# A change to a kernel

A Trainium2 kernel in raw Bass. Each change is traced through the code before it is run; then its result is given, and at the end why.

## The inputs

From the reference program:

~~~python
kernel_name = 'mk_decoder_preln_d2_seqx_r4_7cac3d'
~~~

The reference program's inputs, by name, type and shape:

~~~text
x: float32 [2, 1024, 256]
ctx_1024: float32 [2, 77, 256]
fside_BxSxS2_0: float32 [2, 1024, 77]
L0_attn_in_proj_w: float32 [1024, 256]
L0_attn_conv_w: float32 [512, 1, 4]
L0_attn_conv_b: float32 [512]
L0_attn_x_proj_w: float32 [48, 512]
L0_attn_dt_proj_w: float32 [512, 16]
L0_attn_dt_proj_b: float32 [512]
L0_attn_A_log: float32 [512, 16]
L0_attn_D: float32 [512]
L0_attn_out_proj_w: float32 [256, 512]
L0_xattn_Wq: float32 [256, 256]
L0_xattn_bq: float32 [256]
L0_xattn_Wk: float32 [256, 256]
L0_xattn_bk: float32 [256]
L0_xattn_Wv: float32 [256, 256]
L0_xattn_bv: float32 [256]
L0_xattn_Wo: float32 [256, 256]
L0_xattn_bo: float32 [256]
L0_xattn_distance_scaling: float32 []
L0_ffn_wg: float32 [256, 8]
L0_ffn_w1: float32 [8, 256, 1024]
L0_ffn_w2: float32 [8, 1024, 256]
L1_attn_ln1_g: float32 [256]
L1_attn_ln1_b: float32 [256]
L1_attn_ln2_g: float32 [256]
L1_attn_ln2_b: float32 [256]
L1_attn_ln3_g: float32 [256]
L1_attn_ln3_b: float32 [256]
L1_attn_w_pot: float32 [256, 2]
L1_attn_b_pot: float32 [2]
L1_attn_w_bk: float32 [2, 256]
L1_attn_b_bk: float32 [256]
L1_attn_w_qkv: float32 [256, 1536]
L1_attn_b_qkv: float32 [1536]
L1_attn_w_out: float32 [512, 256]
L1_attn_b_out: float32 [256]
L1_attn_w_ff1: float32 [256, 1024]
L1_attn_b_ff1: float32 [1024]
L1_attn_w_ff2: float32 [1024, 256]
L1_attn_b_ff2: float32 [256]
L1_xattn_Wq: float32 [256, 256]
L1_xattn_bq: float32 [256]
L1_xattn_Wk: float32 [256, 256]
L1_xattn_bk: float32 [256]
L1_xattn_Wv: float32 [256, 256]
L1_xattn_bv: float32 [256]
L1_xattn_Wo: float32 [256, 256]
L1_xattn_bo: float32 [256]
L1_ffn_gate_w: float32 [8, 256]
L1_ffn_w1: float32 [8, 1024, 256]
L1_ffn_w2: float32 [8, 256, 1024]
L1_ffn_w3: float32 [8, 1024, 256]
~~~

## The kernel

This version passes the check below. Parts that the changes do not touch are left out, as marked.

~~~python
from contextlib import ExitStack
import concourse.bass as bass
from concourse import mybir
from concourse.bass import ds
ALU = mybir.AluOpType
ACT = mybir.ActivationFunctionType
F32 = mybir.dt.float32
BF16 = mybir.dt.bfloat16
F32R = mybir.dt.float32r
U32 = mybir.dt.uint32
AX_X = mybir.AxisListType.X
P = 128
# ... lines 13 to 20 left out
        self.eng, self.sem, self.n, self.base, self.k = eng, sem, 0, None, 0
# ... lines 22 to 45 left out
        sem = g.semaphores(name + "_")
# ... lines 47 to 196 left out
        sem = g.semaphores("m_")
# ... lines 198 to 751 left out
FIRST = 9
PW = 2 * SK
G4 = 4
def attention(g, a, pre, sparse):
    nc = g.nc
    ps, PS = g.ps, g.PS
    with ExitStack() as ctx:
        sb = lambda n, s, dt=F32: ctx.enter_context(nc.sbuf_tensor(pre + n, s, dt))
        sem = g.semaphores(pre)
# ... lines 761 to 813 left out
        kept = FIRST if sparse else NT
# ... lines 815 to 821 left out
        with nc.Block() as block:
# ... lines 823 to 902 left out
            def _(pe):
# ... lines 904 to 954 left out
                def weigh_values(i):
# ... lines 956 to 958 left out
                    if before >= kept:
                        pe.wait_ge(x_ready, before - kept + 1)
# ... lines 961 to 972 left out
                def project(i):
# ... lines 974 to 978 left out
                    if i < kept:
                        pe.matmul(out, g.ident[:, :], g.X[:, i, :], start=True, stop=False)
                    for h in range(2):
                        ins = pe.matmul(out, OT[:, i % 2, h * P:(h + 1) * P], wo[:, h, :],
                                        start=(h == 0 and i >= kept), stop=(h == 1))
# ... lines 984 to 1030 left out
            def _(act):
# ... lines 1032 to 1082 left out
                if sparse:
                    for first, last in groups:
                        for n in range(first, last + 2):
# ... lines 1086 to 1089 left out
                            if first <= n - 2 < min(last, kept):
# ... lines 1091 to 1230 left out
        sem = g.semaphores(pre + "r_")
# ... lines 1232 to 1280 left out
def ffn0(g, a):
    nc, PS = g.nc, g.PS
    with ExitStack() as ctx:
        sb = lambda n, s, dt=F32: ctx.enter_context(nc.sbuf_tensor("f0_" + n, s, dt))
        sem = g.semaphores("f0_")
# ... lines 1286 to 1298 left out
        kept = g.XT[:, :, :].rearrange("p k n -> p (k n)").rearrange("p (b d) -> p b d", d=D)
# ... lines 1300 to 1310 left out
        ids_summed, ids_ready, outs_ready, scattered = sem("ids_summed"), sem("ids_ready"), sem("outs_ready"), sem("scattered")
# ... lines 1312 to 1319 left out
        with nc.Block() as block:
            @block.sync
            def _(sp):
# ... lines 1323 to 1348 left out
                sp.wait_ge(scattered, 16 * NB)
# ... lines 1350 to 1355 left out
            def _(pool):
# ... lines 1357 to 1376 left out
                def gather(k):
                    pool.indirect_dma_start(out=kept[:, k, :], out_offset=None, in_=xn_rows,
                                            in_offset=bass.IndirectOffsetOnAxis(ap=slot_row[:, k:k + 1], axis=0),
                                            bounds_check=T, oob_is_err=False).then_inc(rows_in[k], 16)
                def scatter(k):
                    pool.wait_ge(eo_copied, k + 1)
                    pool.indirect_dma_start(out=y_rows, out_offset=bass.IndirectOffsetOnAxis(ap=slot_out[:, k:k + 1], axis=0),
                                            in_=kept[:, k, :], in_offset=None, bounds_check=T + NB * P,
                                            oob_is_err=False).then_inc(scattered, 16)
# ... lines 1386 to 1397 left out
                for e in range(E):
# ... lines 1399 to 1402 left out
                    for k in range(CB * e, CB * (e + 1)):
                        scatter(k)
            @block.tensor
            def _(pe):
# ... lines 1407 to 1423 left out
                def take_rows(e):
                    for s in range(CB):
# ... lines 1426 to 1428 left out
                        for k in range(KD):
                            ins = pe.transpose(PS[s][:, k * P:(k + 1) * P], kept[:, CB * e + s, k * P:(k + 1) * P], g.ident[:, :])
# ... lines 1431 to 1464 left out
            def _(act):
# ... lines 1466 to 1482 left out
                def results(e):
                    for s in range(CB):
                        act.wait_ge(eo_ready, CB * e + s + 1)
                        act.activation(kept[:, CB * e + s, :], PS[5 + s][:, 0:D], ACT.Copy).then_inc(eo_copied, 1)
# ... lines 1487 to 1565 left out
                ch(dve.tensor_tensor(gk[:, :], gate[:, :], keep[:, :], ALU.mult))
                up_banks = (PS[2], PS[3], PS[4], PS[7])
                def rows_low(e):
                    for s in range(CB):
                        dve.wait_ge(dit_ready, CB * e + s + 1)
                        rows = slice(s * P, (s + 1) * P)
                        dve.tensor_tensor(DIT[:, 1, e % 2, :, rows], PS[s][:, 0:D].rearrange("p (k n) -> p k n", k=KD),
                                          DIT[:, 0, e % 2, :, rows].bitcast(F32), ALU.subtract).then_inc(ditl_ready, 1)
                rows_low(0)
                for e in range(E):
                    for f in range(FC):
                        n = FC * e + f
                        dve.wait_ge(hth_ready, n + 1)
                        dve.scalar_tensor_tensor(HT[:, 1, e % 2, f, :], up_banks[n % 4][:, 0:CAP], 0.0,
                                                 HT[:, 0, e % 2, f, :].bitcast(F32), ALU.max, ALU.subtract).then_inc(ht_ready, 1)
                    if e + 1 < E:
                        rows_low(e + 1)
                    if 1 <= e and e + 1 < E:
                        low_down_first(e + 1)
                for t in range(NT):
                    if t % 4 == 0:
                        dve.wait_ge(gathered[t // 4], 16)
                    dve.scalar_tensor_tensor(g.X[:, t, :], XN[:, t, :], gk[:, t:t + 1], g.X[:, t, :], ALU.mult, ALU.add).then_inc(added, 1)
                    g.keep_stats(dve, g.stats, g.X, added, t)
                g.keep_stats(dve, g.stats, g.X, added, NT)
    g.x_stats = g.stats
MB = 2 * T // P + E - 1
KEPT = 16
def ffn1(g, a):
    nc, PS = g.nc, g.PS
    I32 = mybir.dt.int32
    with ExitStack() as ctx:
        sb = lambda n, s, dt=F32: ctx.enter_context(nc.sbuf_tensor("f1_" + n, s, dt))
        sem = g.semaphores("f1_")
        WSZ = 2 * KD * F + FC * D
        PART = WSZ // 3
        W = sb("W", [P, 4 * WSZ], F32R)
        stage = sb("stage", [P, 3, PART])
        XN = sb("XN", [P, NT, D])
        rt = Router(g, ctx, "f1_")
        OH1, OH2, AB, MK, LG = (sb(n, [P, NT, E]) for n in ("OH1", "OH2", "AB", "MK", "LG"))
        m1, m2, low, mult1, mult2, t1 = (sb(n, [P, NT]) for n in ("m1", "m2", "low", "mult1", "mult2", "t1"))
        SL, BK, LW = (sb(n, [P, 2, NT]) for n in ("SL", "BK", "LW"))
        SLI = sb("SLI", [P, 2, NT], I32)
        lane, tile_no, pair_no = sb("lane", [P, P]), sb("tile_no", [P, NT]), sb("pair_no", [P, 2])
        slot_id, unused = sb("slot_id", [P, MB]), sb("unused", [P, MB])
        slot_row = sb("slot_row", [P, MB], I32)
        slot_out = sb("slot_out", [P, MB], U32)
        nb, start, ends = (sb(n, [P, E]) for n in ("nb", "start", "ends"))
        nbi = sb("nbi", [P, E], I32)
        blk = sb("blk", [P, MB])
        cmp = sb("cmp", [P, MB, E])
        tab = sb("tab", [P, 3, MB + 1])
        tabi = sb("tabi", [P, 3, MB + 1], I32)
        zeros = sb("zeros", [P, 2])
        DI = sb("DI", [P, 4, D])
        kept = g.XT[:, :, :].rearrange("p k n -> p (k n)").rearrange("p (b d) -> p b d", d=D)
        DIT = sb("DIT", [P, 2, 2, KD, P], F32R)
        onehots = same_place(nc, "f1_onehots", [P, 2, NT, P + 3 * MB], BF16)
        AH, EQ, BH = onehots[:, :, :, 0:P], onehots[:, :, :, P:P + MB], onehots[:, :, :, P + MB:P + 3 * MB]
        HT = sb("HT", [P, 2, 2, FC, P], F32R)
        SG, HH = (XN[:, 8 * q:8 * q + 8, :].rearrange("p t d -> p (t d)").rearrange("p (u f) -> p u f", f=F) for q in range(2))
        EO = sb("EO", [P, 2, D])
        GR = W[:, 0:2 * NT * D].bitcast(F32).rearrange("p (t q d) -> p t q d", q=2, d=D)
        rows_in = nc.dram_tensor("f1_rows_in", (MB * P, D), F32).ap()
        rows_out = nc.dram_tensor("f1_rows_out", (MB * P, D), F32).ap()
        xn_rows = nc.dram_tensor("f1_xn_rows", (T + 1, D), F32).ap()
        y_rows = nc.dram_tensor("f1_y_rows", (2 * T + 1 + MB * P, D), F32).ap()
        ln = LayerNorm(g, ctx, "f1_ln", g.X, XN, g.XT, PS[0:4], stats=g.x_stats)
        chain, wg_loaded = sem("chain"), sem("wg_loaded")
        w_first, w_loaded = ([sem(f"{n}{i}") for i in range(3)] for n in ("w_first", "w_loaded"))
        zeroed, xn_stored, consts = sem("zeroed"), sem("xn_stored"), sem("consts")
        slots_ready, eq_ready, ah_ready = sem("slots_ready"), sem("eq_ready"), sem("ah_ready")
        bt_ready, bp_ready = sem("bt_ready"), sem("bp_ready")
        ids_summed, ids_ready, scattered = sem("ids_summed"), sem("ids_ready"), sem("scattered")
        first_in = [sem(f"first_in{i}") for i in range(KEPT)]
        spill_in, spill_out, fetched = ([sem(f"{n}{i}") for i in range(4)] for n in ("spill_in", "spill_out", "fetched"))
        slot_free = [sem(f"slot_free{i}") for i in range(MB - 2 - 2 * KEPT)]
        di_loaded = [sem(f"di_loaded{i}") for i in range(4)]
        dtp_ready, dit_ready = sem("dtp_ready"), sem("dit_ready")
        h1_ready, h3_ready, sg_ready, hh_ready = sem("h1_ready"), sem("h3_ready"), sem("sg_ready"), sem("hh_ready")
        htp_ready, ht_ready, eo_ready, eo_copied = sem("htp_ready"), sem("ht_ready"), sem("eo_ready"), sem("eo_copied")
        stored = [sem(f"stored{i}") for i in range(2)]
        gathered = [sem(f"gathered{i}") for i in range(NT // 4)]
        hi_ready, lo_ready, ditl_ready, htl_ready = sem("hi_ready"), sem("lo_ready"), sem("ditl_ready"), sem("htl_ready")
        added, room_free, out_stored = sem("added"), sem("room_free"), sem("out_stored")
        WPARTS = ("f1_w1", "f1_w3", "f1_w2")
        def high_part(p):
            at = (p // 3 % 2) * 2 * WSZ + p % 3 * PART
            return W[:, at:at + PART]
        def low_part(p):
            at = (p // 3 % 2) * 2 * WSZ + WSZ + p % 3 * PART
            return W[:, at:at + PART]
        with nc.Block() as block:
            @block.sync
            def _(sp):
                sp.dma_start(rt.wg[:, :, :], a["f1_wg"]).then_inc(wg_loaded, 16)
                for q in range(3):
                    sp.dma_start(stage[:, q, :], a[WPARTS[q]][0]).then_inc(w_first[q], 16)
                sp.wait_ge(zeroed, 1)
                sp.dma_start(xn_rows[0:1, :].rearrange("a (p c) -> (a p) c", c=2), zeros[:, :]).then_inc(xn_stored, 16)
                for j in range(NT // 4):
                    sp.wait_ge(ln.xn_ready, 4 * (j + 1))
                    sp.dma_start(xn_rows[1 + 4 * j * P:1 + 4 * (j + 1) * P, :].rearrange("(t p) d -> p t d", p=P),
                                 XN[:, 4 * j:4 * j + 4, :]).then_inc(xn_stored, 16)
                for p in range(3, 9):
                    sp.wait_ge(lo_ready, p - 2)
                    sp.dma_start(stage[:, p % 3, :], a[WPARTS[p % 3]][p // 3]).then_inc(w_first[p % 3], 16)
                for n in range(MB - KEPT):
                    k = KEPT + n
                    sp.wait_ge(spill_in[n % 4], 16 * (n // 4 + 1))
                    sp.dma_start(rows_in[k * P:(k + 1) * P, :], DI[:, n % 4, :]).then_inc(spill_out[n % 4], 16)
                LAG = 4
                for n in range(MB - KEPT + LAG):
                    k = KEPT + n
                    if k < MB:
                        if n >= 4:
                            sp.wait_ge(dtp_ready, k - 3)
                        else:
                            sp.wait_ge(spill_out[n], 16 * ((MB - KEPT + 3 - n) // 4))
                        sp.dma_start(DI[:, n % 4, :], rows_in[k * P:(k + 1) * P, :]).then_inc(di_loaded[n % 4], 16)
                    o = k - LAG
                    if KEPT <= o < MB - 2:
                        sp.wait_ge(eo_copied, o + 1)
                        sp.dma_start(rows_out[o * P:(o + 1) * P, :], EO[:, o % 2, :]).then_inc(stored[o % 2], 16)
                for free in slot_free:
                    sp.wait_ge(free, 16)
                sp.wait_ge(scattered, 16 * (MB - len(slot_free)))
                for j in range(NT // 4):
                    sp.dma_start(GR[:, 4 * j:4 * j + 4, :, :],
                                 y_rows[1 + 8 * j * P:1 + 8 * (j + 1) * P, :].rearrange("(t p q) d -> p t q d", p=P, q=2)).then_inc(
                        gathered[j], 16)
                for j in range(NT // 4):
                    sp.wait_ge(added, 8 * (j + 1))
                    sp.dma_start(g.out[:, 4 * j:4 * j + 4, :], g.X[:, 4 * j:4 * j + 4, :]).then_inc(out_stored, 16)
                sp.wait_ge(out_stored, 16 * (NT // 4))
            @block.gpsimd
            def _(pool):
                pool.memset(zeros[:, :], 0.0).then_inc(zeroed, 1)
                rt.pool(pool)
                pool.iota(blk[:, :], pattern=[[1, MB]], base=0, channel_multiplier=0,
                          allow_small_or_imprecise_dtypes=True).then_inc(consts, 1)
                pool.iota(unused[:, :], pattern=[[P, MB]], base=2 * T + 1, channel_multiplier=1,
                          allow_small_or_imprecise_dtypes=True).then_inc(consts, 1)
                pool.iota(lane[:, :], pattern=[[1, P]], base=0, channel_multiplier=0,
                          allow_small_or_imprecise_dtypes=True).then_inc(consts, 1)
                pool.iota(tile_no[:, :], pattern=[[1, NT]], base=0, channel_multiplier=0,
                          allow_small_or_imprecise_dtypes=True).then_inc(consts, 1)
                pool.iota(pair_no[:, :], pattern=[[1, 2]], base=1, channel_multiplier=2,
                          allow_small_or_imprecise_dtypes=True).then_inc(consts, 1)
                def load(p):
                    if p < 3 * E:
                        pool.dma_start(stage[:, p % 3, :], a[WPARTS[p % 3]][p // 3]).then_inc(w_loaded[p % 3], 16)
                def split(e):
                    for q in range(3):
                        p = 3 * e + q
                        hi, lo = high_part(p), low_part(p)
                        if e == 2:
                            pool.wait_ge(w_first[q], 16 * 3)
                        else:
                            pool.wait_ge(w_loaded[q], 16 * (e - 2))
                        pool.tensor_tensor(hi, stage[:, q, :], zeros[:, 0:1].to_broadcast([P, PART]), ALU.add).then_inc(hi_ready, 1)
                        pool.wait_ge(hi_ready, p + 1)
                        pool.tensor_tensor(lo, stage[:, q, :], hi.bitcast(F32), ALU.subtract).then_inc(lo_ready, 1)
                        pool.wait_ge(lo_ready, p + 1)
                        load(p + 3)
                pool.wait_ge(zeroed, 1)
                pool.wait_ge(xn_stored, 16 * (1 + NT // 4))
                pool.wait_ge(ids_ready, 1)
                for k in range(MB):
                    n = k - KEPT
                    if n >= 4:
                        pool.wait_ge(spill_out[n % 4], 16 * (n // 4))
                    pool.indirect_dma_start(out=kept[:, k, :] if n < 0 else DI[:, n % 4, :], out_offset=None, in_=xn_rows,
                                            in_offset=bass.IndirectOffsetOnAxis(ap=slot_row[:, k:k + 1].bitcast(U32), axis=0),
                                            bounds_check=T, oob_is_err=False).then_inc(first_in[k] if n < 0 else spill_in[n % 4], 16)
                pool.wait_ge(slots_ready, 1)
                pool.wait_ge(lo_ready, 6)
                for e in range(2, E):
                    last = pool.value_load(tabi[0:1, 2, e - 2:e - 1], min_val=0, max_val=MB)
                    pool.wait_ge(eo_ready, last + 1)
                    pool.sem_inc(room_free, 1)
                    pool.wait_ge(room_free, e - 1)
                    split(e)
                def scatter(k, rows, done):
                    pool.indirect_dma_start(out=y_rows, out_offset=bass.IndirectOffsetOnAxis(ap=slot_out[:, k:k + 1], axis=0),
                                            in_=rows, in_offset=None, bounds_check=2 * T + MB * P, oob_is_err=False).then_inc(done, 16)
                def fetch_back(n):
                    if n == 0:
                        pool.wait_ge(scattered, 16 * KEPT)
                    if n >= KEPT:
                        pool.wait_ge(slot_free[n - KEPT], 16)
                    pool.wait_ge(stored[n % 2], 16 * (n // 2 + 1))
# ... lines 1759 to 1764 stand in the diff
                    if i < last:
                        fetch_back(i)
                    n = i - 2
                    if n >= 0:
                        pool.wait_ge(fetched[n % 4], 16 * (n // 4 + 1))
                        scatter(KEPT + n, kept[:, n % KEPT, :], slot_free[n] if n < len(slot_free) else scattered)
                for k in range(MB - 2, MB):
                    pool.wait_ge(eo_copied, k + 1)
                    scatter(k, EO[:, k % 2, :], scattered)
            @block.tensor
            def _(pe):
                for n in range(32):
                    pe.transpose(PS[7][:, 0:P], g.ident[:, :], g.ident[:, :])
                for t in range(NT + 2):
                    if t < NT:
                        ln.pe_tile(pe, t)
                    if t == 2:
                        pe.wait_ge(wg_loaded, 16)
                    if t >= 2:
                        rt.pe_logits_tile(pe, ln, t - 2)
                rt.pe_counts(pe)
                for q in range(2):
                    pe.wait_ge(bt_ready, q + 1)
                    pe.wait_ge(bp_ready, q + 1)
                    for t in range(NT):
                        if t % 8 == 0:
                            pe.wait_ge(ah_ready, 2 * q + t // 8 + 1)
                        ins = pe.matmul(PS[7][:, 0:2 * MB], AH[:, q, t, :], BH[:, q, t, :], start=(q == 0 and t == 0),
                                        stop=(q == 1 and t == NT - 1))
                ins.then_inc(ids_summed, 1)
                def take_rows(k):
                    n = k - KEPT
                    if n < 0:
                        pe.wait_ge(first_in[k], 16)
                    else:
                        pe.wait_ge(di_loaded[n % 4], 16 * (n // 4 + 1))
                    rows = kept[:, k, :] if n < 0 else DI[:, n % 4, :]
                    if k >= 1:
                        pe.wait_ge(ditl_ready, k)
                    for kd in range(KD):
                        ins = pe.transpose(PS[6][:, kd * P:(kd + 1) * P], rows[:, kd * P:(kd + 1) * P], g.ident[:, :])
                    ins.then_inc(dtp_ready, 1)
                def up(k):
                    ex = pe.value_load(tabi[0:1, 0, k:k + 1], min_val=0, max_val=E - 1)
                    room = pe.value_load(tabi[0:1, 1, k:k + 1], min_val=0, max_val=2 * WSZ)
                    pe.wait_ge(lo_ready, ex * 3 + 2)
                    pe.wait_ge(ditl_ready, k + 1)
                    for w, ready, used in ((0, h1_ready, sg_ready), (1, h3_ready, hh_ready)):
                        if k >= 1:
                            pe.wait_ge(used, k)
                        for hf in range(2):
                            for kd in range(KD):
                                at = room + (w * KD * F + kd * F + hf * 512)
                                ins = products(pe, PS[2 * w + hf][:, :], DIT[:, 0, k % 2, kd, :], DIT[:, 1, k % 2, kd, :],
                                               W[:, ds(at, 512)], W[:, ds(at + WSZ, 512)], kd == 0, kd == KD - 1)
                        ins.then_inc(ready, 1)
                    return ex, room
                def turn(k):
                    pe.wait_ge(hh_ready, k + 1)
                    if k >= 1:
                        pe.wait_ge(htl_ready, 2 * k)
                    for hf in range(2):
                        for c in range(4):
                            f = 4 * hf + c
                            ins = pe.transpose(PS[7 if hf else 4][:, c * P:(c + 1) * P], HH[:, k % 2, f * P:(f + 1) * P], g.ident[:, :])
                        ins.then_inc(htp_ready, 1)
                def down(k, ex, room):
                    pe.wait_ge(lo_ready, ex * 3 + 3)
                    pe.wait_ge(htl_ready, 2 * k + 2)
                    if k >= 1:
                        pe.wait_ge(eo_copied, k)
                    for f in range(FC):
                        at = room + (2 * KD * F + f * D)
                        ins = products(pe, PS[5][:, 0:D], HT[:, 0, k % 2, f, :], HT[:, 1, k % 2, f, :],
                                       W[:, ds(at, D)], W[:, ds(at + WSZ, D)], f == 0, f == FC - 1)
                    ins.then_inc(eo_ready, 1)
                pe.wait_ge(slots_ready, 1)
                pe.sem_inc(eo_ready, 1)
                take_rows(0)
                for k in range(MB + 1):
                    if k >= 1:
# ... lines 1846 to 1854 left out
            def _(act):
# ... lines 1856 to 1873 left out
                for k in range(MB + 1):
# ... lines 1875 to 1884 left out
                    if k >= 1:
                        act.wait_ge(eo_ready, k + 1)
                        n = k - 1 - KEPT
                        if n >= 2:
                            act.wait_ge(stored[n % 2], 16 * (n // 2))
                        act.activation(kept[:, k - 1, :] if n < 0 else EO[:, n % 2, :], PS[5][:, 0:D], ACT.Copy).then_inc(eo_copied, 1)
# ... lines 1891 to 2068 left out
            self.sp = sb("sp", [P, 5, CL + NT])
# ... lines 2070 to 2089 left out
        sem = g.semaphores("h_")
# ... lines 2091 to 2114 left out
        CH, Dn, DD, nDi, sp, CT, tm, mx, rc = x.CH, x.Dn, x.DD, x.nDi, x.sp, x.CT, x.tm, x.mx, x.rc
# ... lines 2116 to 2774 left out
        sem = g.semaphores("g_")
# ... lines 2776 to 2849 left out
def build(nc, a, out, which=range(6)):
# ... lines 2851 to 2917 left out
def make(nc, d, which=range(6)):
# ... lines 2919 to 2931 left out
~~~

## The check

Each version is built for the chip and then run in the instruction-level simulator with its race detector on. The run must end, and the outputs must be finite and agree with the reference within bounds. A version can fail by a data race, a semaphore race, a deadlock, NaN or inf, wrong values, a read of memory that it has not written, or a refusal by the build. The simulator fills memory that was never written with NaN and refuses most reads of bytes that still belong to an earlier tile.

## Change 1, to the kernel above

~~~diff
--- before.py
+++ after.py
@@ -1759,6 +1759,8 @@
                     pool.dma_start(kept[:, n % KEPT, :], rows_out[(KEPT + n) * P:(KEPT + n + 1) * P, :]).then_inc(fetched[n % 4], 16)
                 for k in range(KEPT):
                     pool.wait_ge(eo_copied, k + 1)
+                    if k >= 2:
+                        pool.wait_ge(scattered, 16 * (k - 1))
                     scatter(k, kept[:, k, :], scattered)
                 last = MB - 2 - KEPT
                 for i in range(last + 2):
~~~

### Trace

1. The diff has one hunk, in the `pool` program of `ffn1`. In `for k in range(KEPT)`, between the wait on `eo_copied` and `scatter(k, kept[:, k, :], scattered)`, it adds `pool.wait_ge(scattered, 16 * (k - 1))` for `k >= 2`. Only the semaphore `scattered` is touched. No buffer, bank, shape or index changes.

2. Is the new name usable here? `scattered = sem("scattered")` is made in `ffn1`, and the same engine already waits on it in `fetch_back(0)`. The operand is an integer from 16 at k=2 to 224 at k=15, so the instruction is of a kind already in use.

3. Who increments `scattered`? `scatter(k, rows, done)` ends in `.then_inc(done, 16)`. The first loop passes `scattered` for k=0..15. Later, `slot_free[n] if n < len(slot_free) else scattered` passes it for the late spill tiles, and the last loop passes it for `MB - 2` and `MB - 1`. All of these are issued from `pool` after the changed point of their own trip.

4. Can the new wait hang? At k=2, scatters 0 and 1 have been issued, which will bring 32 in total, and the wait asks for 16. At k=9 nine have been issued (144) and the wait asks for 128. At k=15 fifteen have been issued (240) and the wait asks for 224. Each threshold lies below what is already on its way, and no issued scatter needs anything further from `pool`. No cycle arises.

5. Does the delay reach another engine? While `pool` waits, `act` writes `kept[:, k - 1, :]` with n<0 and no wait on a scatter, and `pe` goes on. Every `split(e)`, for e from 2 on, precedes this loop, so weight loading is not held up. The scatters only start later.

6. Which increments can satisfy the wait? At k=2, nothing has made `pool` wait for scatter 0 before issuing scatter 1: k=1 has only `pool.wait_ge(eo_copied, 2)`. So two DMAs are in flight on one semaphore, each bringing 16, and the wait asks for 16. Scatter 0 can supply the 16, scatter 1 can, or a mixture such as 9 and 7.

7. Does the shared queue order them? The Trainium skill's DMA page says that a DMA's +1 writes come from up to 16 engines that finish independently, and that when two DMAs in flight share one semaphore, a wait for the earlier one's count can pass on the later one's early completions. It also says that DMAs through the same engine are not ordered in completion, and that nothing orders them across engines. Issue order on `pool` therefore does not make the first 16 belong to scatter 0.

8. Does a middle trip restore certainty? At k=9, scatters 0..8 are issued and the threshold is 128 of 144. The wait leaves 16 unaccounted for, and these may belong to scatter 8 or be missing from scatter 7 or an earlier one. Even if the wait of k=8 passed at 112 of 128, its missing 16 could be any scatter's. The ambiguity stays on every trip from 2 to 15, because the threshold is always one DMA below the issued total.

9. Does the rest of `ffn1` wait on such a partial count? `pool.wait_ge(scattered, 16 * KEPT)` in `fetch_back(0)` comes after exactly 16 scatters: the full total. `sp.wait_ge(scattered, 16 * (MB - len(slot_free)))` is the full final total. `xn_stored` is awaited only at `16 * (1 + NT // 4)`, its total. Where single completions matter, separate semaphores are used: `first_in[k]`, `slot_free[n]`, and `fetched[n % 4]`, whose next increment on an index follows a wait on the previous one. The added line is the one printed wait on `scattered` for a count below what is outstanding.

10. Is data endangered? The wait protects nothing that scatter k needs: its source `kept[:, k, :]` is ordered by `eo_copied`, and `fetch_back(0)` still waits for all 256 before reusing `kept`. Every access order of the passing code remains, so no data race and no wrong value follows. The fault lies only in the semaphore.

11. Weighing: no build refusal, hang or memory hazard is found. At k=2 the wait for 16 can be met by either of two unordered increments of 16, on every schedule, since scatter 1 is always issued before that wait. A race detector that checks semaphores should report it there. The forecast is a semaphore race; the remaining doubt is whether the detector takes same-queue DMA increments as ordered, or tolerates the ambiguity since no data depends on it.

Verdict before the run: it fails with a semaphore race (chance of passing: 7 in 100).

### Result

The version failed with a semaphore race.

~~~text
SemaphoreRace: Pool (I-17825) waits for semaphore $136 f1_scattered >= 16, which can be met by Pool (I-17817) (incremented it to 16) and also by Pool (I-17821) (incremented it to 32): on hardware the wait may pass after either.
~~~

## Trying a fix

Step 6 found it: the `>= 16` of I-17825 is the k=2 wait, and I-17817 (to 16) and I-17821 (to 32) are scatters 0 and 1 on `f1_scattered`. Consecutive scatters need separate semaphores, each awaited in full, which keeps the change's two in flight.

~~~diff
--- before.py
+++ after.py
@@ -1639,4 +1639,5 @@
         bt_ready, bp_ready = sem("bt_ready"), sem("bp_ready")
         ids_summed, ids_ready, scattered = sem("ids_summed"), sem("ids_ready"), sem("scattered")
+        scattered_odd = sem("scattered_odd")
         first_in = [sem(f"first_in{i}") for i in range(KEPT)]
         spill_in, spill_out, fetched = ([sem(f"{n}{i}") for i in range(4)] for n in ("spill_in", "spill_out", "fetched"))
@@ -1691,5 +1692,6 @@
                 for free in slot_free:
                     sp.wait_ge(free, 16)
-                sp.wait_ge(scattered, 16 * (MB - len(slot_free)))
+                sp.wait_ge(scattered_odd, 16 * (KEPT // 2))
+                sp.wait_ge(scattered, 16 * (MB - len(slot_free) - KEPT // 2))
                 for j in range(NT // 4):
                     sp.dma_start(GR[:, 4 * j:4 * j + 4, :, :],
@@ -1753,5 +1755,6 @@
                 def fetch_back(n):
                     if n == 0:
-                        pool.wait_ge(scattered, 16 * KEPT)
+                        pool.wait_ge(scattered, 16 * (KEPT // 2))
+                        pool.wait_ge(scattered_odd, 16 * (KEPT // 2))
                     if n >= KEPT:
                         pool.wait_ge(slot_free[n - KEPT], 16)
@@ -1760,7 +1763,8 @@
                 for k in range(KEPT):
                     pool.wait_ge(eo_copied, k + 1)
+                    done = scattered_odd if k % 2 else scattered
                     if k >= 2:
-                        pool.wait_ge(scattered, 16 * (k - 1))
-                    scatter(k, kept[:, k, :], scattered)
+                        pool.wait_ge(done, 16 * (k // 2))
+                    scatter(k, kept[:, k, :], done)
                 last = MB - 2 - KEPT
                 for i in range(last + 2):
~~~

Before scatter k, its parity's semaphore has exactly `k // 2` scatters issued, and the wait asks for all of them. `fetch_back(0)` and `sp` now await 128 on the odd one; the even one owes 128, then 16 * 18 = 288 more, matching the new total in `sp`. Nothing waits on a partial count of these two semaphores. The remaining risk is one extra semaphore in the budget, since the helper that makes them is left out. Chance of passing: 93 in 100.

The patched version passed the check.

The pass confirms that no wait is left that either of two scatters in flight can meet; it was not run on a chip. The patch cures the fault: at k=15 the odd semaphore has seven scatters issued and the wait asks for all 112. The change is kept, scatter k now waiting for all of scatter k-2, which the shared count could not promise, at the price of one more semaphore. The forecast's 128 and 288 add up to the 16 * 26 that `sp` awaits. No other printed wait needs mending.

## Why change 1 failed

The deciding rule for a wait for at least a count of DMA increments is that an increment it did not count must be ordered after the wait or after the counted increments; scatter 1's is neither. Before the change, `wait_ge(scattered, 16 * KEPT)` asked for all 256.

On a chip the wait could indeed pass early, but no data hangs on it: `eo_copied` orders each source. By the code, only the checker objects.

The trace in hindsight. The forecast was right. Steps 6 and 8 decided it and hold. One side remark is false: step 3 says all scatters are issued "after the changed point of their own trip", but only the 16 of `for k in range(KEPT)` have such a point; the other 18 on `scattered` come from later loops. The conclusion does not rest on it. The result settles the doubt of step 11: the checker does not take two scatters from the same Pool queue as ordered in completion, and it reports the ambiguity though no data depends on it. The patched version passed with two in flight.

To carry over. When a wait is added on a semaphore shared by a stream of DMAs, compare its threshold with the total that may be issued by then: if it is below that total and the DMAs it does not count are not ordered after the completion of those it counts, wait for the full total or give each DMA in flight its own semaphore, as `scattered` and `scattered_odd` do by the parity of k.
